# A change to a kernel

A Trainium2 kernel in Tile for eight cores. Each change is traced through the code before it is run; then its result is given, and at the end why.

## The inputs

From the reference program:

~~~python
kernel_name = 'mk_xattn_ffn_d1_seqx_r2_544798'
~~~

The reference program's inputs, by name, type and shape, before any split over the cores:

~~~text
x: bfloat16 [16, 256, 2048]
ctx_4096: bfloat16 [16, 256, 2048]
L0_xattn_Wq: bfloat16 [512, 256]
L0_xattn_Wk: bfloat16 [512, 256]
L0_xattn_Wv: bfloat16 [512, 256]
L0_xattn_Wo: bfloat16 [256, 512]
L0_xattn_bo: bfloat16 [256]
L0_xattn_g: bfloat16 [1, 256, 1]
L0_ffn_gate_w: bfloat16 [8, 2048]
L0_ffn_lora_A: bfloat16 [8, 64, 2048]
L0_ffn_lora_B: bfloat16 [8, 2048, 64]
~~~

## The kernel

This version passes the check below.

~~~python
from contextlib import ExitStack
import concourse.bass as bass
import concourse.tile as tile
from concourse import mybir
from concourse.kernels.custom_comms.mesh import tile_mesh_allgather_device
from concourse.kernels.custom_comms.operand import get_peer_info
from concourse.libnrt import ArmIdentity
ALU = mybir.AluOpType
ACTF = mybir.ActivationFunctionType
BF = mybir.dt.bfloat16
F32 = mybir.dt.float32
X = mybir.AxisListType.X
NODE = 128
CORES = ("core_a", "core_b", "hbm")
N = 2048
def input_shard_spec():
    return {
        "x": (CORES, None, None),
        "ctx_4096": (CORES, None, None),
        "L0_ffn_lora_A": (CORES, None, None),
        "L0_ffn_lora_B": (None, CORES, None),
    }
def _pa_by_logical():
    arms = [ArmIdentity(k, n=NODE) for k in range(NODE)]
    return {a.logical: a.pa for a in arms}
def kernel(tc, ins, outs):
    with ExitStack() as es:
        _kernel(es, tc, ins, outs)
def _kernel(es, tc, ins, outs):
    nc = tc.nc
    out = outs[0]
    groups = [list(range(8))]
    x_in, c_in = ins["x"], ins["ctx_4096"]
    es.enter_context(nc.allow_low_precision("bf16 compute"))
    pa_of = _pa_by_logical()
    cst = es.enter_context(tc.sbuf_pool(name="cst", bufs=1))
    wk = es.enter_context(tc.sbuf_pool(name="wk", bufs=1))
    psp = es.enter_context(tc.psum_pool(name="psp", bufs=1))
    dr = es.enter_context(tc.tile_pool(name="dr", bufs=1, space=bass.MemoryType.DRAM))
    V, T, G_, S_ = nc.vector, nc.tensor, nc.gpsimd, nc.scalar
    def psum(tag, bufs, shape=(128, 512), dt=F32):
        return psp.tile(list(shape), dt, tag=tag, name=tag, bufs=bufs)
    def big():
        return psum("ps", 5)
    def aux(shape, dt):
        return psum("aux", 1, shape, dt)
    S_.preload_act_table_set("natural_log_exp_and_others")
    st0 = wk.tile([128, 8192], BF, tag="E", name="st0", bufs=2)
    bt = [dict() for _ in range(2)]
    def load_w(k, name, rows):
        t = st0[:, k * 1024:(k + 1) * 1024].rearrange("p (t c) -> p t c", t=rows // 128)
        nc.sync.dma_start(out=t, in_=ins[name].rearrange("(t p) c -> p t c", p=128))
        return t
    def load_nat(d, key, src):
        t = wk.tile([128, 2, N], BF, tag="nat", name=key, bufs=2)
        for cc in range(2):
            nc.sync.dma_start(out=t[:, cc], in_=src[cc * 128:(cc + 1) * 128, :])
        d[key] = t
    def load_y(d, key, src):
        t = wk.tile([128, 8, 512], BF, tag="Y", name=key, bufs=2)
        for a in range(4):
            nc.sync.dma_start(
                out=t[32 * a:32 * a + 32],
                in_=src[:, a * 512:(a + 1) * 512].rearrange("(b i) n -> i b n", i=32),
            )
        d[key] = t
    wk_n = load_w(0, "L0_xattn_Wk", 512)
    ctx0 = wk.tile([128, 2, N], BF, tag="nat", name="ctx", bufs=2)
    for h in range(2):
        for cc in range(2):
            nc.sync.dma_start(
                out=ctx0[:, cc].rearrange("p (a h k) -> p a h k", a=4, h=2)[:, :, h],
                in_=c_in[0, cc * 128:(cc + 1) * 128, :].rearrange("p (a h k) -> p a h k", a=4, h=2)[:, :, h],
            )
    bt[0]["ctx"] = ctx0
    wq_n = load_w(1, "L0_xattn_Wq", 512)
    load_nat(bt[0], "x", x_in[0])
    load_y(bt[0], "cY", c_in[0])
    wv_n = load_w(2, "L0_xattn_Wv", 512)
    wo_n = load_w(3, "L0_xattn_Wo", 256)
    load_y(bt[0], "xY", x_in[0])
    a_sb = st0[0:64, 4096:6144]
    nc.sync.dma_start(out=a_sb, in_=ins["L0_ffn_lora_A"][0])
    b_sb = wk.tile([128, 2, 8, 64], BF, tag="MT", name="b_sb", bufs=2)
    for k in range(2):
        nc.sync.dma_start(out=b_sb[:, k], in_=ins["L0_ffn_lora_B"][:, k * 128:(k + 1) * 128, :].rearrange("e p r -> p e r"))
    g_sb = st0[0:8, 6144:8192]
    nc.sync.dma_start(out=g_sb, in_=ins["L0_ffn_gate_w"][:, :])
    borow = cst.tile([1, 256], BF, name="borow")
    nc.sync.dma_start(out=borow[:], in_=ins["L0_xattn_bo"].rearrange("(o c) -> o c", o=1))
    grow = cst.tile([1, 256], BF, name="grow")
    nc.sync.dma_start(out=grow[:], in_=ins["L0_xattn_g"].rearrange("a c b -> a (c b)"))
    ident = cst.tile([128, 128], BF, name="ident")
    identf = cst.tile([128, 128], F32, name="identf")
    for t in (ident, identf):
        G_.memset(t[:], 1.0)
        G_.affine_select(
            out=t[:], in_=t[:], pattern=[[-1, 128]], compare_op=ALU.is_equal,
            fill=0.0, base=0, channel_multiplier=1,
        )
    sel = cst.tile([128, 4, 128], BF, name="sel")
    G_.memset(sel[:], 0.0)
    for t in range(4):
        for hh in range(2):
            G_.memset(sel[64 * hh:64 * hh + 64, t].rearrange("p (k e) -> p k e", e=8)[:, :, 2 * t + hh], 1.0)
    onesr = cst.tile([1, 128], BF, name="onesr")
    G_.memset(onesr[:], 1.0)
    onesc = cst.tile([128, 1], BF, name="onesc")
    G_.memset(onesc[:], 1.0)
    ind0 = cst.tile([1, 128], BF, name="ind0")
    G_.memset(ind0[:], 0.0)
    G_.memset(ind0[:, 0:64], 1.0)
    mhalf = cst.tile([128, 16], F32, name="mhalf")
    G_.memset(mhalf[:], -0.5)
    iota8 = cst.tile([128, 8], F32, name="iota8")
    G_.iota(iota8[:], [[1, 8]], base=0, channel_multiplier=0, allow_small_or_imprecise_dtypes=True)
    ones128 = cst.tile([128, 128], BF, name="ones128")
    G_.memset(ones128[:], 1.0)
    bd = cst.tile([128, 4, 128], BF, name="bd")
    G_.memset(bd[:], 0.0)
    x1t = []
    for b in range(2):
        t = cst.tile([128, 16, 2, 144], BF, name=f"x1t{b}")
        x1t.append(t)
    def transp_w(src, nt, nc_, name):
        p = aux([128, nc_, nt * 128], BF)
        for cc in range(nc_):
            for t in range(nt):
                T.transpose(p[:, cc, t * 128:(t + 1) * 128], src[:, t, cc * 128:(cc + 1) * 128], ident[:])
        o = cst.tile([128, nc_, nt * 128], BF, name=name)
        S_.activation(out=o[:], in_=p[:], func=ACTF.Copy)
        return o
    wkT = transp_w(wk_n, 4, 2, "wkT")
    pw = big()
    for _ in range(6):
        T.matmul(pw[:], lhsT=ident[:], rhs=sel[:].rearrange("p t c -> p (t c)"), start=True, stop=True)
    env = {"wqT": transp_w(wq_n, 4, 2, "wqT")}
    def prep_q():
        p = aux([128, 4, 128], BF)
        for t in range(4):
            T.transpose(p[:, t, :], sel[:, t, :], ident[:])
        bsel = cst.tile([128, 4, 128], BF, name="bsel")
        S_.activation(out=bsel[:], in_=p[:], func=ACTF.Copy, scale=0.25)
        env["bsel"] = bsel
    def prep_v():
        env["wvT"] = transp_w(wv_n, 4, 2, "wvT")
    def prep_o():
        env["woT"] = transp_w(wo_n, 2, 4, "woT")
        bo8 = cst.tile([1, 256], BF, name="bo8")
        V.tensor_scalar(out=bo8[:], in0=borow[:], scalar1=8.0, scalar2=None, op0=ALU.mult)
        env["bo8"] = bo8
    def prep_g():
        gbc = cst.tile([128, 256], BF, name="gbc")
        pg = aux([128, 256], F32)
        T.matmul(pg[:], lhsT=onesr[:], rhs=grow[:], start=True, stop=True)
        V.tensor_scalar(out=gbc[:], in0=pg[:], scalar1=16.0, scalar2=None, op0=ALU.mult)
        env["gbc"] = gbc
    AT = cst.tile([128, 8, 16, 64], BF, name="AT")
    BT = cst.tile([128, 8, 4, 256], BF, name="BT")
    at_loc = cst.tile([128, 16, 64], BF, name="at_loc")
    b_loc = cst.tile([128, 4, 256], BF, name="b_loc")
    gw = cst.tile([128, 16, 9], BF, name="gw")
    mean_t = cst.tile([128, 64], F32, name="mean_t")
    sgb = cst.tile([128, 8], F32, name="sgb")
    def centre(o, raw, w):
        p = aux([128, 64], F32)
        for m in range(16):
            T.matmul(p[:, 0:w], lhsT=ones128[:], rhs=raw[:, m, :], start=m == 0, stop=m == 15)
        V.tensor_scalar(out=mean_t[:, 0:w], in0=p[:, 0:w], scalar1=1.0 / N, scalar2=None, op0=ALU.mult)
        V.tensor_tensor(out=o, in0=raw, in1=mean_t[:, 0:w].unsqueeze(1).broadcast_to([128, 16, w]), op=ALU.subtract)
    def prep_a():
        ag_p = wk.tile([128, 2, 16, 4, 32], BF, tag="xT", name="ag_p", bufs=1)
        env["ag_p"] = ag_p
        a_p, g_p = ag_p[0:64, 0], ag_p[0:8, 1]
        V.tensor_copy(a_p.rearrange("r m a j -> r a m j"), a_sb.rearrange("r (a m j) -> r a m j", a=4, j=32))
        V.tensor_copy(g_p.rearrange("r m a j -> r a m j"), g_sb.rearrange("r (a m j) -> r a m j", a=4, j=32))
        p = aux([128, 16, 64], BF)
        for m in range(16):
            T.transpose(p[:, m, :], a_p[:, m].rearrange("r a j -> r (a j)"), ident[0:64, 0:64])
        raw_t = wk.tile([128, 2, 512], BF, tag="GT", name="raw_t")
        raw = raw_t[:].rearrange("p k (m c) -> p (k m) c", c=64)
        V.tensor_copy(raw, p[:])
        centre(at_loc[:], raw, 64)
    def prep_b():
        p = aux([128, 4, 256], BF)
        for k in range(2):
            for t in range(4):
                T.transpose(p[:, t, k * 128:(k + 1) * 128], b_sb[:, k, 2 * t:2 * t + 2, :].rearrange("p e r -> p (e r)"), ident[:])
        V.tensor_copy(b_loc[:], p[:])
        with tc.collective(replica_groups=groups, shared_outs=[AT[:], BT[:]], sems=1) as cc:
            (s0,) = cc.sems
            i1 = cc.remote_dma_broadcast_einops(
                AT[:].rearrange("p r m c -> p r (m c)"), at_loc[:].rearrange("p m c -> p (m c)"), remote_sem=s0, repeat="R p f -> S p R f")
            i2 = cc.remote_dma_broadcast_einops(
                BT[:].rearrange("p r t c -> p r (t c)"), b_loc[:].rearrange("p t c -> p (t c)"), remote_sem=s0, repeat="R p f -> S p R f")
            cc.wait_inc(s0, i1 + i2, acquire=[AT[:], BT[:]])
    def prep_gate():
        g_p = env["ag_p"][0:8, 1]
        p = aux([128, 16, 8], BF)
        for m in range(16):
            T.transpose(p[:, m, :], g_p[:, m].rearrange("r a j -> r (a j)"), ident[0:8, 0:8])
        G_.memset(gw[:], 1.0)
        V.tensor_copy(gw[:, :, 0:8], p[:])
        for b in range(2):
            for ct in range(2):
                G_.tensor_copy(x1t[b][:, :, ct, 128:137], gw[:])
        p = aux([128, 8], F32)
        for m in range(16):
            T.matmul(p[:], lhsT=ones128[:], rhs=gw[:, m, 0:8], start=m == 0, stop=m == 15)
        V.tensor_copy(sgb[:], p[:])
    chk = cst.tile([128, 2, 4], F32, name="chk")
    def in_range(o, src, n, lo, hi):
        jk = wk.tile([128, 512], BF, tag="jk", name="jk", bufs=1)
        V.tensor_scalar(out=jk[:, 0:n], in0=src, scalar1=lo, scalar2=0.0, op0=ALU.is_ge, op1=ALU.add, accum_out=o[:, 0:1])
        V.tensor_scalar(out=jk[:, 0:n], in0=src, scalar1=hi, scalar2=0.0, op0=ALU.is_le, op1=ALU.add, accum_out=o[:, 1:2])
    def slow_k(ctx, ek):
        for t in range(4):
            ps_ = [big() for _ in range(4)]
            mx = wk.tile([128, 8], F32, tag="mxs", name="mxs", bufs=2)
            for a in range(4):
                for cc_ in range(2):
                    T.matmul(ps_[a][:], lhsT=wkT[:, cc_, t * 128:(t + 1) * 128], rhs=ctx[:, cc_, a * 512:(a + 1) * 512], start=cc_ == 0, stop=cc_ == 1)
                V.tensor_reduce(out=mx[:, a:a + 1], in_=ps_[a][:], axis=X, op=ALU.max)
            V.tensor_reduce(out=mx[:, 4:5], in_=mx[:, 0:4], axis=X, op=ALU.max)
            V.tensor_scalar(out=mx[:, 4:5], in0=mx[:, 4:5], scalar1=-1.0, scalar2=None, op0=ALU.mult)
            kd = wk.tile([128, 16, 256], BF, tag="xT", name="kd", bufs=1)
            for a in range(4):
                S_.activation(out=kd[:, :, 32 * a:32 * a + 32], in_=ps_[a][:].rearrange("p (m j) -> p m j", j=32), func=ACTF.Exp, bias=mx[:, 4:5])
            for g in range(2):
                pt = aux([128, 8, 128], BF)
                for m in range(8):
                    T.transpose(pt[:, m, :], kd[:, 8 * g + m, 0:128], ident[:])
                V.tensor_copy(ek[:, 8 * g:8 * g + 8, t * 128:(t + 1) * 128], pt[:])
    def slow_q(x, mv, rs, e):
        xv = wk.tile([128, 2, 16, 4, 32], BF, tag="cv", name="xv")
        for cc_ in range(2):
            V.tensor_scalar(out=xv[:, cc_].rearrange("p m a j -> p a m j"), in0=x[:, cc_].rearrange("p (a m j) -> p a m j", a=4, j=32),
                            scalar1=mv[:, cc_, 0:1], scalar2=rs[:, cc_:cc_ + 1], op0=ALU.subtract, op1=ALU.mult)
        for m in range(16):
            p = big()
            for cc_ in range(2):
                T.matmul(p[:], lhsT=xv[:, cc_, m].rearrange("p a j -> p (a j)"), rhs=env["wqT"][:, cc_, :], start=cc_ == 0, stop=cc_ == 1)
            mx = wk.tile([128, 8], F32, tag="mxs", name="mxq", bufs=2)
            V.tensor_reduce(out=mx[:], in_=p[:].rearrange("p (h d) -> p h d", h=8), axis=X, op=ALU.max)
            f = wk.tile([128, 512], F32, tag="l", name="f")
            f3 = f[:].rearrange("p (h d) -> p h d", h=8)
            V.tensor_tensor(out=f3, in0=p[:].rearrange("p (h d) -> p h d", h=8), in1=mx[:].unsqueeze(2).broadcast_to([128, 8, 64]), op=ALU.subtract)
            S_.activation(out=f[:], in_=f[:], func=ACTF.Exp)
            V.tensor_reduce(out=mx[:], in_=f3, axis=X, op=ALU.add)
            V.reciprocal(mx[:], mx[:])
            rb = wk.tile([128, 16, 32], BF, tag="rb", name="rbq", bufs=2)
            fb = rb[:].rearrange("p m j -> p (m j)")
            V.tensor_tensor(out=fb.rearrange("p (h d) -> p h d", h=8), in0=f3, in1=mx[:].unsqueeze(2).broadcast_to([128, 8, 64]), op=ALU.mult)
            pt = aux([128, 4, 128], BF)
            for t in range(4):
                T.transpose(pt[:, t, :], fb[:, t * 128:(t + 1) * 128], ident[:])
            V.tensor_copy(e[:, :, m].rearrange("p t a j -> p t (a j)"), pt[:])
    def stage1(b, first, slow=False):
        d = bt[b]
        ctx, x = d["ctx"], d["x"]
        cv = wk.tile([128, 2, 16, 4, 32], BF, tag="cv", name="cv")
        for h in range(2):
            for cc_ in range(2):
                o = cv[:, cc_, 8 * h:8 * h + 8].rearrange("p m a j -> p a m j")
                i = ctx[:, cc_].rearrange("p (a m j) -> p a m j", a=4, j=32)[:, :, 8 * h:8 * h + 8]
                V.tensor_copy(o, i)
        ek = wk.tile([128, 16, 512], BF, tag="E", name="ek", bufs=2)
        cT = wk.tile([128, 16, 258], BF, tag="cT", name="cT")
        G_.memset(cT[:, :, 256:258], 1.0)
        def cT_part(h):
            V.transpose(
                out=cT[:, 2 * h:2 * h + 2, 0:256].rearrange("p m (b i) -> p b m i", i=32),
                in_=d["cY"][:, :, 64 * h:64 * h + 64].rearrange("p b (m j) -> p b m j", j=32),
            )
        if slow:
            slow_k(ctx, ek)
        for m in range(16):
            if not slow:
                p = big()
                for cc_ in range(2):
                    T.matmul(p[:], lhsT=cv[:, cc_, m].rearrange("p a j -> p (a j)"), rhs=wkT[:, cc_, :], start=cc_ == 0, stop=cc_ == 1)
                S_.activation(out=ek[:, m, :], in_=p[:], func=ACTF.Exp)
            if m == (1 if first else 8):
                mv = wk.tile([128, 2, 2], F32, tag="mv", name="mv", bufs=2)
                for cc_ in range(2):
                    st = wk.tile([128, 4, 6], F32, tag="st", name="st", bufs=2)
                    for k in range(4):
                        V.bn_stats(st[:, k, :], x[:, cc_, k * 512:(k + 1) * 512])
                    V.bn_aggr(mv[:, cc_, :], st[:])
                rs = wk.tile([128, 2], F32, tag="rs", name="rs", bufs=2)
                V.tensor_scalar(out=rs[:], in0=mv[:, :, 1], scalar1=1e-5, scalar2=None, op0=ALU.add)
                G_.tensor_tensor(out=rs[:], in0=rs[:], in1=mhalf[:, 0:2], op=ALU.pow)
                mu2 = wk.tile([128, 2, 2], BF, tag="mu2", name="mu2", bufs=2)
                V.tensor_scalar(out=mu2[:, :, 0], in0=mv[:, :, 0], scalar1=-1.0, scalar2=None, op0=ALU.mult)
                V.scalar_tensor_tensor(out=mu2[:, :, 1], in0=mv[:, :, 0], scalar=-1.0, in1=mu2[:, :, 0], op0=ALU.mult, op1=ALU.subtract)
                wqs = wk.tile([128, 2, 512], BF, tag="wqs", name="wqs", bufs=2)
                for cc_ in range(2):
                    V.tensor_scalar(out=wqs[:, cc_, :], in0=env["wqT"][:, cc_, :], scalar1=rs[:, cc_:cc_ + 1], scalar2=None, op0=ALU.mult)
            if m % 2 == 1:
                cT_part(m // 2)
            yield 2
            if m == 4:
                yield "k5"
        yield "k"
        if not slow:
            pb = big()[:, 0:8].rearrange("p (t k) -> p t k", t=4)
            for t in range(4):
                for cc_ in range(2):
                    T.matmul(pb[:, t, :], lhsT=wqs[:, cc_, t * 128:(t + 1) * 128], rhs=mu2[:, cc_, :], start=cc_ == 0, stop=cc_ == 1)
            bq = wk.tile([128, 4], F32, tag="bq", name="bq", bufs=2)
            V.tensor_reduce(out=bq[:], in_=pb, axis=X, op=ALU.add)
        e = wk.tile([128, 4, 16, 4, 32], BF, tag="E", name="e", bufs=2)
        d["e"] = e
        if slow:
            slow_q(x, mv, rs, e)
        for a in range(0 if slow else 4):
            for t in range(4):
                p = big()
                for cc_ in range(2):
                    T.matmul(p[:], lhsT=wqs[:, cc_, t * 128:(t + 1) * 128], rhs=x[:, cc_, a * 512:(a + 1) * 512], start=cc_ == 0, stop=cc_ == 1)
                S_.activation(out=e[:, t, :, a, :], in_=p[:].rearrange("p (m j) -> p m j", j=32), func=ACTF.Exp, bias=bq[:, t:t + 1])
                if first:
                    fn = {2: prep_q, 4: prep_v, 6: prep_o, 8: prep_g, 10: prep_a, 12: prep_b, 14: prep_gate}.get(4 * a + t)
                    if fn:
                        fn()
                yield 2
        if not slow:
            pS = big()
            for t in range(4):
                for a in range(4):
                    T.matmul(pS[32 * a:32 * a + 32, :], lhsT=sel[:, t, 0:32], rhs=e[:, t, :, a, :], start=t == 0, stop=t == 3)
            in_range(chk[:, b, 0:2], pS[:], 512, 1e-18, 1e18)
            l = wk.tile([128, 512], F32, tag="l", name="l")
            S_.activation(out=l[:], in_=pS[:], func=ACTF.Ln)
            r = wk.tile([128, 512], BF, tag="r", name="r")
            S_.activation(out=r[:], in_=l[:], func=ACTF.Exp, scale=-1.0)
            yield 4
        GT = wk.tile([128, 2, 512], BF, tag="GT", name="GT")
        rz = wk.tile([128, 4], F32, tag="rz", name="rz", bufs=2)
        zs = wk.tile([128, 4], F32, tag="zs", name="zs", bufs=2)
        def g_mm(t):
            p = big()
            for m in range(16):
                T.matmul(p[:, 0:257], lhsT=ek[:, m, t * 128:(t + 1) * 128], rhs=cT[:, m, 0:257], start=m == 0, stop=m == 15)
                if m % 4 == 3:
                    yield 2
                if t > 0 and m in (3, 9):
                    bcast(t - 1, m // 6)
                if t == 3 and m in (6, 12):
                    bcast(3, m // 12)
            V.tensor_copy(zs[:, t:t + 1], p[:, 256:257])
            V.reciprocal(rz[:, t:t + 1], zs[:, t:t + 1])
            gs = wk.tile([128, 256], BF, tag="gs", name="gs", bufs=2)
            S_.activation(out=gs[:], in_=p[:, 0:256], func=ACTF.Copy, scale=rz[:, t:t + 1])
            d["gs"] = gs
        def g_tr(t):
            gs = d["gs"]
            p2 = aux([128, 2, 128], BF)
            for cc_ in range(2):
                T.transpose(p2[:, cc_, :], gs[:, cc_ * 128:(cc_ + 1) * 128], ident[:])
            S_.activation(out=GT[:, :, t * 128:(t + 1) * 128], in_=p2[:], func=ACTF.Copy)
        def bcast(t, pair):
            if slow:
                return
            pr = [big() for _ in range(2)]
            for k in range(2):
                a = 2 * pair + k
                T.matmul(pr[k][:], lhsT=env["bsel"][32 * a:32 * a + 32, t, :], rhs=r[32 * a:32 * a + 32, :], start=True, stop=True)
            for k in range(2):
                a = 2 * pair + k
                ev = e[:, t, :, a, :]
                if a == 0:
                    V.tensor_tensor(out=ev, in0=ev, in1=pr[k][:].rearrange("p (m j) -> p m j", j=32), op=ALU.mult)
                else:
                    rb = wk.tile([128, 16, 32], BF, tag="rb", name="rb", bufs=2)
                    S_.activation(out=rb[:].rearrange("p m j -> p (m j)"), in_=pr[k][:], func=ACTF.Copy)
                    V.tensor_tensor(out=ev, in0=ev, in1=rb[:], op=ALU.mult)
        yield from g_mm(0)
        for t in range(1, 4):
            g_tr(t - 1)
            yield from g_mm(t)
        if not slow:
            in_range(chk[:, b, 2:4], zs[:], 4, 1e-30, 1e30)
        yield "G"
        g_tr(3)
        yield 2
        p = aux([128, 4, 128], F32)
        for t in range(4):
            for cc_ in range(2):
                T.matmul(p[:, t, :], lhsT=env["wvT"][:, cc_, t * 128:(t + 1) * 128], rhs=GT[:, cc_, t * 128:(t + 1) * 128], start=cc_ == 0, stop=cc_ == 1)
        S_.activation(out=bd[0:64, :, 0:64], in_=p[0:64, :, 0:64], func=ACTF.Copy)
        S_.activation(out=bd[64:128, :, 64:128], in_=p[64:128, :, 64:128], func=ACTF.Copy)
        yield 2
        MT = wk.tile([128, 4, 256], BF, tag="MT", name="MT", bufs=2)
        for h in range(2):
            p = aux([128, 2, 256], F32)
            for k in range(2):
                t = 2 * h + k
                T.matmul(p[:, k, :], lhsT=bd[:, t, :], rhs=env["woT"][:, t, :], start=True, stop=t != 0)
                if t == 0:
                    T.matmul(p[:, k, :], lhsT=ind0[:], rhs=env["bo8"][:], start=False, stop=True)
            S_.activation(out=MT[:, 2 * h:2 * h + 2, :], in_=p[:], func=ACTF.Copy, scale=0.125)
            yield 2
        d["MT"] = MT
    land0 = dr.tile([2, 2, 8, 128, 1024], BF, name="land0")
    sl_out = dr.tile([2, 256, N], BF, name="sl_out")
    sl_all = dr.tile([8, 2, 256, N], BF, name="sl_all")
    bad = cst.tile([128, 16], BF, name="bad")
    bad8 = cst.tile([128, 8, 16], BF, name="bad8")
    def share_flags(tcc):
        good = wk.tile([128, 1], F32, tag="good", name="good")
        V.tensor_reduce(out=good[:], in_=chk[:].rearrange("p b k -> p (b k)"), axis=X, op=ALU.add)
        G_.memset(bad[:], 0.0)
        V.tensor_scalar(out=bad[:, 0:1], in0=good[:], scalar1=2063.5, scalar2=None, op0=ALU.is_lt)
        inc = tcc.remote_dma_broadcast_einops(bad8[:], bad[:], remote_sem=tcc.sems[16], repeat="R p f -> S p R f")
        tcc.wait_inc(tcc.sems[16], inc, acquire=[bad8[:]])
    def open_landing(b):
        if b == 0:
            slots = [[[land0[ct, h, r] for r in range(1, 8)] for h in range(2)] for ct in range(2)]
            whole = [land0[:]]
        else:
            tiles = [wk.tile([128, 8, 1024], BF, tag="E", name=f"lE{k}", bufs=2) for k in range(2)]
            tiles += [wk.tile([128, 4, 1024], BF, tag="nat", name=f"lN{k}", bufs=2) for k in range(2)]
            tiles.append(wk.tile([128, 4, 1024], BF, tag="cv", name="lC"))
            flat = [t[:, k] for t in tiles for k in range(t.shape[1])]
            slots = [[flat[14 * ct + 7 * h:14 * ct + 7 * h + 7] for h in range(2)] for ct in range(2)]
            whole = [t[:] for t in tiles]
        es2 = ExitStack()
        tcc = es2.enter_context(tc.collective(replica_groups=groups, shared_outs=whole + ([bad8[:]] if b else []), sems=17 if b else 4, alternate_barrier_sems=True))
        return es2, tcc, slots
    out_v = out.rearrange("(r b) c (a h n) -> b h r c a n", b=2, a=4, h=2)
    def stage2(b, slow=False):
        d = bt[b]
        e, MT, x1 = d["e"], d["MT"], x1t[b]
        xT = wk.tile([128, 16, 256], BF, tag="xT", name="xT", bufs=1)
        def xT_part(h):
            V.transpose(
                out=xT[:, 2 * h:2 * h + 2].rearrange("p m (b i) -> p b m i", i=32),
                in_=d["xY"][:, :, 64 * h:64 * h + 64].rearrange("p b (m j) -> p b m j", j=32),
            )
        accG = psum("pG", 1)
        accA = [None, None]
        def g_mm(m):
            for ct in range(2):
                T.matmul(accG[:, ct * 137:ct * 137 + 137], lhsT=x1[:, m, ct, 0:128], rhs=x1[:, m, ct, 0:137],
                         start=m == 0 and ct == 0, stop=m == 15, skip_group_check=True)
        def a_mm(ct, m):
            if m == 0:
                accA[ct] = big() if b == 1 and ct == 1 else psum("pA", 1)
            T.matmul(accA[ct][:], lhsT=x1[:, m, ct, 0:128], rhs=AT[:, :, m, :], start=m == 0, stop=m == 15)
        LAG = 3
        for k in range(8 + LAG):
            if k < 8:
                xT_part(k)
                p = big()
                for h in range(2):
                    for t in range(4):
                        T.matmul(p[:, h * 256:(h + 1) * 256], lhsT=e[:, t, 2 * k + h].rearrange("p a j -> p (a j)"), rhs=MT[:, t, :], start=t == 0, stop=t == 3)
                ss = wk.tile([128, 2], F32, tag="ss", name="ss", bufs=4)
                for h in range(2):
                    junk = wk.tile([128, 256], BF, tag="junk", name="junk", bufs=2)
                    S_.activation(out=junk[:], in_=p[:, h * 256:(h + 1) * 256], func=ACTF.Square, accum_out=ss[:, h:h + 1])
                V.tensor_scalar(out=ss[:], in0=ss[:], scalar1=1e-24, scalar2=None, op0=ALU.max)
                G_.tensor_tensor(out=ss[:], in0=ss[:], in1=mhalf[:, 0:2], op=ALU.pow)
                tt = wk.tile([128, 2, 256], BF, tag="tt", name="tt", bufs=3)
                for h in range(2):
                    V.scalar_tensor_tensor(out=tt[:, h, :], in0=p[:, h * 256:(h + 1) * 256], scalar=ss[:, h:h + 1], in1=env["gbc"][:], op0=ALU.mult, op1=ALU.mult)
                V.tensor_tensor(out=x1[:, 2 * k:2 * k + 2, :, 0:128], in0=tt[:].rearrange("p h (c q) -> p h c q", c=2),
                                in1=xT[:, 2 * k:2 * k + 2, :].rearrange("p h (c q) -> p h c q", c=2), op=ALU.add)
                yield 4
            if k >= LAG:
                for h in range(2):
                    m = 2 * (k - LAG) + h
                    g_mm(m)
                    a_mm(0, m)
                yield 3.2
        yield "m"
        def gate_w():
            gv = accG[:, 0:274].rearrange("p (c k) -> p c k", c=2)
            sm = wk.tile([128, 2, 64], F32, tag="sm", name="sm", bufs=2)
            nm, var, rstd = sm[:, :, 0], sm[:, :, 1], sm[:, :, 2]
            V.tensor_scalar(out=nm, in0=gv[:, :, 136], scalar1=-1.0 / N, scalar2=None, op0=ALU.mult)
            dg = wk.tile([128, 128], BF, tag="dg", name="dg", bufs=2)
            for ct in range(2):
                V.scalar_tensor_tensor(out=dg[:], in0=gv[:, ct, 0:128], scalar=1.0 / N, in1=identf[:], op0=ALU.mult, op1=ALU.mult, accum_out=sm[:, ct, 1:2])
            V.tensor_tensor(out=sm[:, :, 3], in0=nm, in1=nm, op=ALU.mult)
            V.tensor_tensor(out=var, in0=var, in1=sm[:, :, 3], op=ALU.subtract)
            V.tensor_scalar(out=var, in0=var, scalar1=0.0, scalar2=1e-5, op0=ALU.max, op1=ALU.add)
            S_.activation(out=rstd, in_=var, func=ACTF.Ln)
            S_.activation(out=rstd, in_=rstd, func=ACTF.Exp, scale=-0.5)
            ix = wk.tile([128, 2, 8], mybir.dt.uint32, tag="ix", name="ix", bufs=2)
            for ct in range(2):
                V.scalar_tensor_tensor(out=sm[:, ct, 8:16], in0=sgb[:], scalar=sm[:, ct, 0:1], in1=gv[:, ct, 128:136], op0=ALU.mult, op1=ALU.add)
            for ct in range(2):
                V.max(out=sm[:, ct, 16:24], in_=sm[:, ct, 8:16])
            V.tensor_tensor(out=sm[:, :, 4], in0=sm[:, :, 17], in1=sm[:, :, 16], op=ALU.subtract)
            for ct in range(2):
                V.max_index(out=ix[:, ct, :], in_max=sm[:, ct, 16:24], in_values=sm[:, ct, 8:16])
            V.tensor_tensor(out=sm[:, :, 4], in0=sm[:, :, 4], in1=rstd, op=ALU.mult)
            S_.activation(out=sm[:, :, 4], in_=sm[:, :, 4], func=ACTF.Exp)
            V.tensor_copy(sm[:, :, 24:32], ix[:])
            def bc(ap):
                return ap.unsqueeze(2).broadcast_to([128, 2, 8])
            io = iota8[:].unsqueeze(1).broadcast_to([128, 2, 8])
            V.tensor_tensor(out=sm[:, :, 32:40], in0=io, in1=bc(sm[:, :, 24]), op=ALU.is_equal)
            V.tensor_tensor(out=sm[:, :, 40:48], in0=io, in1=bc(sm[:, :, 25]), op=ALU.is_equal)
            V.tensor_tensor(out=sm[:, :, 32:40], in0=sm[:, :, 32:40], in1=bc(rstd), op=ALU.mult)
            V.tensor_tensor(out=sm[:, :, 40:48], in0=sm[:, :, 40:48], in1=bc(rstd), op=ALU.mult)
            V.tensor_scalar(out=sm[:, :, 5], in0=sm[:, :, 4], scalar1=1.0, scalar2=None, op0=ALU.add)
            V.tensor_tensor(out=sm[:, :, 40:48], in0=sm[:, :, 40:48], in1=bc(sm[:, :, 4]), op=ALU.mult)
            V.reciprocal(sm[:, :, 5], sm[:, :, 5])
            V.tensor_tensor(out=sm[:, :, 32:40], in0=sm[:, :, 32:40], in1=sm[:, :, 40:48], op=ALU.add)
            wb = wk.tile([128, 2, 8], BF, tag="wb", name="wb", bufs=2)
            V.tensor_tensor(out=wb[:], in0=sm[:, :, 32:40], in1=bc(sm[:, :, 5]), op=ALU.mult)
            env["wb"] = wb
            return sm
        hcs = [None, None]
        def hc_of(ct, sm):
            wb = env["wb"]
            hw = wk.tile([128, 512], BF, tag="hw", name="hw", bufs=2)
            V.tensor_tensor(out=hw[:].rearrange("p (e r) -> p e r", e=8), in0=accA[ct][:].rearrange("p (e r) -> p e r", e=8),
                            in1=wb[:, ct, :].unsqueeze(2).broadcast_to([128, 8, 64]), op=ALU.mult)
            hcs[ct] = hw
        sm = gate_w()
        hc_of(0, sm)
        SPLIT = 16 if b == 0 else 10
        for m in range(SPLIT):
            a_mm(1, m)
            yield 1
        if b == 0:
            hc_of(1, sm)
        if not slow:
            es2, tcc, slots = open_landing(b)
        bv = BT[:].rearrange("p (a h) t (m j) -> p a h t m j", h=2, j=32)
        for ct in range(2):
            hw = hcs[ct]
            pT = aux([128, 4, 128], BF)
            for t in range(4):
                T.transpose(pT[:, t, :], hw[:, t * 128:(t + 1) * 128], ident[:])
            hT = wk.tile([128, 4, 128], BF, tag="hT", name="hT", bufs=2)
            S_.activation(out=hT[:], in_=pT[:], func=ACTF.Copy)
            cs = slice(ct * 128, (ct + 1) * 128)
            for g in range(4):
                h = g // 2
                if g % 2 == 0:
                    ot = wk.tile([128, 4, 256], BF, tag="ot", name="ot", bufs=6)
                p = big()
                for k in range(4):
                    T.matmul(p[:, k * 128:(k + 1) * 128], lhsT=x1[:, 4 * g + k, ct, 0:128], rhs=ident[:], start=k == 0, stop=False, skip_group_check=True)
                for t in range(4):
                    rhs = bv[:, :, h, t, (g % 2) * 4:(g % 2) * 4 + 4, :].rearrange("p a m j -> p m a j")
                    T.matmul(p[:], lhsT=hT[:, t, :], rhs=rhs, start=False, stop=t == 3, skip_group_check=True)
                q = (g % 2) * 128
                S_.activation(out=ot[:, :, q:q + 128].rearrange("p a (m j) -> p m a j", j=32),
                              in_=p[:].rearrange("p (m a j) -> p m a j", m=4, j=32), func=ACTF.Copy)
                if g % 2 == 1 and slow:
                    nc.sync.dma_start(out=sl_out[b, cs].rearrange("c (a h n) -> h c a n", a=4, h=2)[h], in_=ot[:])
                elif g % 2 == 1:
                    nc.sync.dma_start(out=out_v[b, h][0, cs], in_=ot[:])
                    sl = slots[ct][h]
                    k = 2 * ct + h
                    send(tcc, tcc.sems[k:k + 1] if b == 0 else tcc.sems[7 * k:7 * k + 7] if ct == 0 else tcc.sems[12 + k:13 + k], sl, ot)
                    for r_ in (0, 1, 3, 5, 4, 2, 6):
                        nc.sync.dma_start(out=out_v[b, h][1 + r_, cs], in_=sl[r_].rearrange("p (a n) -> p a n", a=4), cond=is0)
                yield 5
            if b == 1 and ct == 0:
                for m in range(SPLIT, 16):
                    a_mm(1, m)
                hc_of(1, sm)
                if not slow:
                    share_flags(tcc)
            if ct == 0:
                yield "b0"
        if not slow:
            es2.close()
    def send(tcc, sems, slots, ot):
        for arm in tc.SwitchCoreId([mybir.EngineType.Pool], n=NODE):
            rank = arm.logical % 8
            if rank == 0:
                tcc.wait_entry_barrier(synchronizes=[])
                if len(sems) == 1:
                    tcc.wait_inc(sems[0], 3 * 16 + 4 * 8, acquire=slots)
                else:
                    for r in range(1, 8):
                        tcc.wait_inc(sems[r - 1], 16 if r < 4 else 8, acquire=[slots[r - 1]])
                continue
            peer = get_peer_info(arm.pa, pa_of[arm.logical - rank])
            sem = sems[0] if len(sems) == 1 else sems[rank - 1]
            tcc.remote_dma(slots[rank - 1], ot[:].rearrange("p a n -> p (a n)"), remote_sem=sem, pid=peer.peer_pid,
                           routing_id=peer.peer_routing_id, dma_engine_mask=peer.peer_dma_mask)
    def run(*gens):
        live = [[0.0, tot, g, mark] for g, tot, mark in gens]
        while live:
            it = min(live, key=lambda s: s[0] / s[1])
            c = next(it[2], None)
            if c is None or (c == it[3] and isinstance(c, str)):
                live.remove(it)
            elif not isinstance(c, str):
                it[0] += c
    pid = nc.sync.partition_id()
    is0 = nc.sync.snap(pid == 0)
    s0, g1, f0, f1 = stage1(0, True), stage1(1, False), stage2(0), stage2(1)
    run((s0, 1, "G"))
    load_nat(bt[1], "ctx", c_in[1])
    load_nat(bt[1], "x", x_in[1])
    load_y(bt[1], "cY", c_in[1])
    load_y(bt[1], "xY", x_in[1])
    run((s0, 8, None), (g1, 10, "k5"))
    run((f0, 58, "m"), (g1, 22, "k"))
    run((f0, 36, "b0"), (g1, 70, "G"))
    run((f0, 20, None), (g1, 8, None))
    run((f1, 1, None))
    pf = aux([1, 128], F32)
    T.matmul(pf[:], lhsT=onesc[:], rhs=bad8[:].rearrange("p r k -> p (r k)"), start=True, stop=True)
    nbad = cst.tile([1, 1], F32, name="nbad")
    V.tensor_reduce(out=nbad[:], in_=pf[:], axis=X, op=ALU.add)
    ibad = cst.tile([1, 1], mybir.dt.int32, name="ibad")
    V.tensor_copy(ibad[:], nbad[:])
    flag = nc.values_load(ibad[0:1, 0:1], min_val=0, max_val=1024)
    with tc.If(flag > 0):
        for b in range(2):
            load_nat(bt[b], "ctx", c_in[b])
            load_nat(bt[b], "x", x_in[b])
            load_y(bt[b], "cY", c_in[b])
            load_y(bt[b], "xY", x_in[b])
            run((stage1(b, False, True), 1, None))
            run((stage2(b, True), 1, None))
        tile_mesh_allgather_device(tc, sl_all[:], sl_out[:], replica_groups=groups)
        for r in range(8):
            nc.sync.dma_start(out=out[2 * r:2 * r + 2], in_=sl_all[r])
~~~

## The check

Each version is built for the chip and then run in the instruction-level simulator with its race detector on. The run must end, and the outputs must be finite and agree with the reference within bounds. A version can fail by a data race, a semaphore race, a deadlock, NaN or inf, wrong values, a read of memory that it has not written, or a refusal by the build. The simulator fills memory that was never written with NaN and refuses most reads of bytes that still belong to an earlier tile. Tile gives a tile its slot at its first write; tiles of one tag take their slots in the order in which the code first writes them, while other ready work may be reordered; a deadlock over slots is found when the kernel is built.

## Change 1, to the kernel above

~~~diff
--- before.py
+++ after.py
@@ -412,8 +412,8 @@
         V.tensor_reduce(out=good[:], in_=chk[:].rearrange("p b k -> p (b k)"), axis=X, op=ALU.add)
         G_.memset(bad[:], 0.0)
         V.tensor_scalar(out=bad[:, 0:1], in0=good[:], scalar1=2063.5, scalar2=None, op0=ALU.is_lt)
-        inc = tcc.remote_dma_broadcast_einops(bad8[:], bad[:], remote_sem=tcc.sems[16], repeat="R p f -> S p R f")
-        tcc.wait_inc(tcc.sems[16], inc, acquire=[bad8[:]])
+        inc = tcc.remote_dma_broadcast_einops(bad8[:], bad[:], remote_sem=tcc.sems[4], repeat="R p f -> S p R f")
+        tcc.wait_inc(tcc.sems[4], inc, acquire=[bad8[:]])
     def open_landing(b):
         if b == 0:
             slots = [[[land0[ct, h, r] for r in range(1, 8)] for h in range(2)] for ct in range(2)]
@@ -426,7 +426,7 @@
             slots = [[flat[14 * ct + 7 * h:14 * ct + 7 * h + 7] for h in range(2)] for ct in range(2)]
             whole = [t[:] for t in tiles]
         es2 = ExitStack()
-        tcc = es2.enter_context(tc.collective(replica_groups=groups, shared_outs=whole + ([bad8[:]] if b else []), sems=17 if b else 4, alternate_barrier_sems=True))
+        tcc = es2.enter_context(tc.collective(replica_groups=groups, shared_outs=whole + ([] if b else [bad8[:]]), sems=16 if b else 5, alternate_barrier_sems=True))
         return es2, tcc, slots
     out_v = out.rearrange("(r b) c (a h n) -> b h r c a n", b=2, a=4, h=2)
     def stage2(b, slow=False):
@@ -460,8 +460,12 @@
                 for h in range(2):
                     junk = wk.tile([128, 256], BF, tag="junk", name="junk", bufs=2)
                     S_.activation(out=junk[:], in_=p[:, h * 256:(h + 1) * 256], func=ACTF.Square, accum_out=ss[:, h:h + 1])
-                V.tensor_scalar(out=ss[:], in0=ss[:], scalar1=1e-24, scalar2=None, op0=ALU.max)
-                G_.tensor_tensor(out=ss[:], in0=ss[:], in1=mhalf[:, 0:2], op=ALU.pow)
+                if b == 1 and k < 5 and not slow:
+                    V.tensor_scalar(out=ss[:], in0=ss[:], scalar1=1e-24, scalar2=None, op0=ALU.max)
+                    S_.activation(out=ss[:], in_=ss[:], func=ACTF.Ln)
+                    S_.activation(out=ss[:], in_=ss[:], func=ACTF.Exp, scale=-0.5)
+                else:
+                    G_.tensor_scalar(out=ss[:], in0=ss[:], scalar1=1e-24, scalar2=-0.5, op0=ALU.max, op1=ALU.pow)
                 tt = wk.tile([128, 2, 256], BF, tag="tt", name="tt", bufs=3)
                 for h in range(2):
                     V.scalar_tensor_tensor(out=tt[:, h, :], in0=p[:, h * 256:(h + 1) * 256], scalar=ss[:, h:h + 1], in1=env["gbc"][:], op0=ALU.mult, op1=ALU.mult)
@@ -567,11 +571,11 @@
                 for m in range(SPLIT, 16):
                     a_mm(1, m)
                 hc_of(1, sm)
-                if not slow:
-                    share_flags(tcc)
             if ct == 0:
                 yield "b0"
         if not slow:
+            if b == 0:
+                share_flags(tcc)
             es2.close()
     def send(tcc, sems, slots, ot):
         for arm in tc.SwitchCoreId([mybir.EngineType.Pool], n=NODE):
~~~

### Trace

1. The diff, hunk by hunk.
 - Hunk 1: `share_flags` broadcasts `bad[:]` into `bad8[:]` on `tcc.sems[4]` instead of `tcc.sems[16]`, and waits on the same index.
 - Hunk 2: `open_landing` puts `bad8[:]` in `shared_outs` for b=0 instead of b=1; semaphore counts go from 4/17 to 5/16.
 - Hunk 3: in `stage2`, the clamp and power on `ss` [128, 2] F32 become VectorE max plus ScalarE Ln/Exp for b=1, k<5, not slow. Otherwise they become one GpSimd `tensor_scalar`.
 - Hunk 4: the `share_flags(tcc)` call leaves the b=1, ct=0 spot and goes to the end of b=0, before `es2.close()`. It touches `chk`, `good`, `bad`, `bad8`.

2. Semaphore indices, b=0. `k = 2 * ct + h` gives 0, 1, 2, 3, and each send takes `tcc.sems[k:k + 1]`, so indices 0 to 3 carry data. The flags take index 4 of a count of 5. No index is shared and none is outside.

3. Semaphore indices, b=1. With ct=0, k=0 takes 0:7 and k=1 takes 7:14. With ct=1, `tcc.sems[12 + k:13 + k]` gives 14 for k=2 and 15 for k=3. The highest is 15 of 16, and the removed index 16 has no remaining user, because `share_flags` is no longer called there. The two collectives together still ask for 21.

4. Does `share_flags` now read `chk` before the second batch has written it? `good` reduces all eight columns of `chk`. Columns `chk[:, 1, 0:2]` come from `in_range(chk[:, b, 0:2], pS[:], ...)` in `stage1(1)`, and `chk[:, 1, 2:4]` from `in_range(chk[:, b, 2:4], zs[:], ...)`, which stands directly before `yield "G"`.
 The driver runs `run((f0, 36, "b0"), (g1, 70, "G"))`, and `while live` ends only when both generators have reached their marks. So g1 has passed the second `in_range` before `run((f0, 20, None), (g1, 8, None))` starts. The tail of f0, where the call now stands, is traced only in that later run.
 Code order therefore puts all four writes for b=1 before the read, and Tile tracks the read-after-write. The b=0 columns are older still. Had the call stood before `yield "b0"`, this would have failed; it stands after the ct loop.

5. The value. Per batch the counts are 512 + 512 + 4 + 4 = 1032, and two batches give 2064. The comparison with 2063.5 yields 0 when all are in range, so the threshold still fits a complete `chk`. Both columns of each pair are written through `accum_out`, so the sum meets no unwritten byte.

6. Can the wait for all eight flags in the middle of the kernel deadlock? On ranks 1 to 7 the Pool order is four sends, then the flag broadcast, then the wait on `sems[4]`. Rank 0 has four data waits, then its own broadcast, then its wait.
 Rank 0's data waits need the peers' sends, which precede the peers' flag waits. The peers' flag waits need rank 0's broadcast, which comes after data that is already sent. That is no cycle.
 The flag also needs each core's g1 up to "G". The Pool work of g1 is `G_.memset(cT[:, :, 256:258], 1.0)` and the `pow` on `rs` at m == 8; both are traced before "k", hence before the first send of b=0. What g1 has left after "G" is TensorE and ScalarE work. The question closes.

7. The Pool then stalls until the slowest core's flag, and f1 follows. For k = 0 to 4 of f1 the power no longer needs Pool; for k = 5, 6, 7 it does and simply waits behind the flags. The flags depend on nothing in f1, so the PSUM slots of tag `ps` held by those `p` tiles are released in due course.

8. What protects `bad8` now? It was written by nothing before this. The broadcast is inside the b=0 collective, whose `shared_outs` names `bad8[:]`, and `tcc.wait_inc(tcc.sems[4], inc, acquire=[bad8[:]])` acquires it. The only reader is `pf`, after f1. `bad` is written by the memset and by VectorE column 0, both tracked before the broadcast reads it. There is one call in total, so neither `bad` nor `good` is overwritten during the transfer.

9. Does b=1 lose a needed exchange? The removed wait was an all-core meeting within the second collective. Rank 0 still waits for all seven senders in each of the four sends, and senders write only to rank 0's slots. Reads of slots are `out_v` DMAs after those acquires.
 The landing tiles of b=1 sit on reused tags `E`, `nat` and `cv`. Their protection is the entry barrier of the collective that lists them in `whole`, which is unchanged. The b=1 collective now has the shape that b=0 had: sends to rank 0 and a close. The internals of the alternating barrier semaphores are not printed; the new all-core flag wait before it adds ordering between the two collectives. The later allgather is inside `tc.If(flag > 0)`, not taken when the flags are zero.

10. The slow path. `stage2(b, True)` never opens `tcc`; the moved call is nested under `if not slow:`, so no undefined `tcc` is met. Its `ss` takes the else branch.

11. Operands of the GpSimd instruction. `ss` is a `wk` SBUF tile in F32, both scalars are immediates, and there is no PSUM operand, which the Trainium skill forbids for that engine. `ALU.pow` already executes on GpSimd for `rs` as `tensor_tensor`. The Trainium skill does not say whether the tensor-scalar form takes pow there; nothing printed excludes it. Arithmetic: max(ss, 1e-24) to the power -0.5, the same value as the two instructions replaced. `mhalf` still has its reader in `stage1`.

12. The Ln/Exp branch. exp(-0.5 ln s) equals s to the power -0.5. `ss` is written by two ScalarE `accum_out` columns, clamped on VectorE, then Ln and Exp in place on ScalarE, then read by `scalar_tensor_tensor`; these are same-tile dependencies that Tile orders.
 Could Ln leave its range or produce inf? The clamp keeps the input at or above 1e-24, so it is positive. The in_range limits 1e-18 and 1e18 elsewhere hint at a narrower trusted range for Ln. `p` is an ordinary attention output: even at 1e-4 per element, 256 squares give about 2.6e-6, far inside. An absolute error near 1e-6 in ln becomes a relative error of the same order, below the bf16 rounding of `tt`.

13. The activation table. The Trainium skill's ScalarE page states that ln and exp share one set, natural_log_exp, which this kernel preloads; a missing function would be given its load. No wrong table results.

14. PSUM banks: no bank, tile or tag is added in PSUM, and `ss` keeps 4 slots. `good` moves earlier in its own tag, with one user. No slot order changes in `E`, `nat` or `cv`.

15. Weighing. No fault was found on a forced schedule. The riskiest new access is the early read of `chk` for the second batch, closed by `run((f0, 36, "b0"), (g1, 70, "G"))` ending before the tail of f0. The remaining doubts are the GpSimd pow form and the unseen barrier code after the last collective, neither of which shows a defect in the printed lines. The version is expected to pass.

Verdict before the run: it passes the check (chance of passing: 85 in 100).

### Result

The version was refused by the build.

~~~text
AssertionError: tensor_scalar on nc.gpsimd: op0=max and op1=pow must each be one of bypass, add, subtract, mult, max, min, is_equal, is_gt, is_ge, is_le, is_lt, the Pool engine's TENSOR_SCALAR op set (neuron-cc: NCC_IXCG966 "Instruction engine check failed (Pool)"; a bit-vector op pair is a Vector-engine-only form there, NCC_IBIR766). not_equal and the bit-vector ops run on nc.vector.tensor_scalar; divide, pow, mod and abs_max on neither engine's tensor_scalar
~~~

## Trying a fix

The message refuses a `tensor_scalar` on `nc.gpsimd` with op0=max and op1=pow: `pow` is outside the op set it lists for Pool, and it adds that neither engine's `tensor_scalar` takes it. The one such line is `G_.tensor_scalar(out=ss[:], ... op0=ALU.max, op1=ALU.pow)` in the else branch of `stage2`, set by hunk 3. The first generator, f0, has b=0 and takes that branch at k=0. Step 11 raised the doubt but took `pow` on `rs` as support; that is a `tensor_tensor` with `mhalf`. A repair must raise to -0.5 by an accepted form while leaving the clamp on Pool, as the change wants. `max` is in the listed set, so the clamp stays there and the former `tensor_tensor` power returns. No other printed `tensor_scalar` uses `pow`.

~~~diff
--- before.py
+++ after.py
@@ -466,5 +466,6 @@
                     S_.activation(out=ss[:], in_=ss[:], func=ACTF.Exp, scale=-0.5)
                 else:
-                    G_.tensor_scalar(out=ss[:], in0=ss[:], scalar1=1e-24, scalar2=-0.5, op0=ALU.max, op1=ALU.pow)
+                    G_.tensor_scalar(out=ss[:], in0=ss[:], scalar1=1e-24, scalar2=None, op0=ALU.max)
+                    G_.tensor_tensor(out=ss[:], in0=ss[:], in1=mhalf[:, 0:2], op=ALU.pow)
                 tt = wk.tile([128, 2, 256], BF, tag="tt", name="tt", bufs=3)
                 for h in range(2):
~~~

The clamp uses only `max`, which the message lists for Pool, and the power has the form that passed before, so this refusal should go. Both instructions cover the same partitions of `ss`, and Tile orders them; no tile or slot is added. The remaining risk is what the refusal hid: the flag exchange moved into the b=0 collective, with 5 and 16 semaphores, and no all-core exchange inside the b=1 collective. Steps 4 to 6 found its order sound, which weighs for a pass. Chance of passing: 82 in 100.

The patched version passed the check.

The run confirms that the build accepts the split form and that the version passes the check; it was not run on a chip. The patch cures the fault and gives up the single fused instruction. The clamp could also return to `V.tensor_scalar`. The moved flags and the Ln/Exp branch passed together, neither tested alone. "The first generator, f0" is wrong: `s0` runs first; f0 is the first `stage2` generator.

## Why change 1 failed

What an engine accepts depends on the instruction form as well as on the op. That rule comes from the build's message. Before the change, VectorE's `tensor_scalar` did the clamp alone, and GpSimd's `tensor_tensor` raised the result to the exponent held in `mhalf`, so each op stood in a form that takes it.

On a chip. The build refuses this version, so no program exists and nothing reaches a chip.

The trace in hindsight. Step 11 went wrong. It met the right operand and closed it with "nothing printed excludes it", after admitting that the tensor-scalar form was unsettled. The first kernel held a hint: it needed a constant tile `mhalf`, a [128, 16] tile of -0.5 that a scalar operand would have made needless. Step 15 listed the doubt, and the verdict still gave 85.

Steps 6 and 7 are also wrong about `tcc.wait_inc`. By default it only declares a count and holds no engine, so Pool does not stall at it. The later access to `bad8` that waits is the `pf` matmul's read. Step 6's conclusion of no cycle stands.

Step 4's last claim is too strong: a call directly before `yield "b0"` would not have failed. There f0 stands at 36 of 36 and g1 at no more than 68 of 70, so `run` takes g1 to "G" first; only a call placed earlier in f0 could read `chk` too soon.

To carry over. When a change fuses two instructions into one, or moves an instruction to another engine, check each op against the op set of the new form on that engine; acceptance of `pow` in `tensor_tensor` does not carry over. A constant tile of exponents in the old code is a reason to suspect that the scalar form was not available.
